# A change to a kernel

A Trainium2 kernel in raw Bass. Each change is traced through the code before it is run; then its result is given, and at the end why.

## The inputs

The reference program's inputs, by name, type and shape:

~~~text
x: float32 [16, 256, 256]
ctx_1024: float32 [16, 256, 256]
L0_attn_W_in: float32 [1024, 256]
L0_attn_b_in: float32 [1024]
L0_attn_conv_w: float32 [512, 1, 4]
L0_attn_conv_b: float32 [512]
L0_attn_W_ssm: float32 [32, 512]
L0_attn_b_ssm: float32 [32]
L0_attn_A: float32 [32, 32]
L0_attn_Bv: float32 [32]
L0_attn_Cv: float32 [32]
L0_attn_Dv: float32 [512]
L0_attn_W_out: float32 [256, 512]
L0_attn_b_out: float32 [256]
L0_xattn_Wq: float32 [256, 256]
L0_xattn_bq: float32 [256]
L0_xattn_Wk: float32 [256, 256]
L0_xattn_bk: float32 [256]
L0_xattn_Wv: float32 [256, 256]
L0_xattn_bv: float32 [256]
L0_xattn_Wo: float32 [256, 256]
L0_xattn_bo: float32 [256]
L0_ffn_Wr: float32 [256, 8]
L0_ffn_W1: float32 [8, 256, 1024]
L0_ffn_W2: float32 [8, 1024, 256]
~~~

## The kernel

This version passes the check below. Parts that the changes do not touch are left out, as marked.

~~~python
from contextlib import ExitStack
import concourse.bass as bass
from concourse import mybir
F32 = mybir.dt.float32
F32R = mybir.dt.float32r
BF16 = mybir.dt.bfloat16
I32 = mybir.dt.int32
U32 = mybir.dt.uint32
ALU = mybir.AluOpType
ACT = mybir.ActivationFunctionType
AX = mybir.AxisListType
P = 128
B, S, D = 16, 256, 256
H, NS, K = 512, 32, 4
NH, HD = 16, 16
E, CAP, F = 8, 640, 1024
NT = B * S
KD = D // P
MH = H // P
EPS = 1e-5
G = 2
NG = B // G
GT = G * S
L = 16
NC = S // L
Q4 = L // 4
FAR = float(1 << 20)
ROW = D + 2
def need(eng, sem, value):
    if isinstance(value, int) and value <= 0:
        return
    eng.wait_ge(sem, value)
class Steps:
    def __init__(self, eng, sem, per_turn, turn):
        self.eng, self.sem, self.per_turn, self.turn, self.n = eng, sem, per_turn, turn, 0
    def done(self, instruction):
        self.n += 1
        instruction.then_inc(self.sem, 1)
# ... lines 39 to 44 stand in the diff
    PARTS = ((HI, HI), (HI, LO), (LO, HI))
    w_raw = T("w_raw", [P, KD, 2, MH, P], F32)
# ... lines 47 to 65 left out
    w_end = T("w_end", [P, Q4, 4, NS], F32)
    w_loc = T("w_loc", [P, Q4, NS], F32)
    w_lag = T("w_lag", [P, 4, 4, NS], F32)
    ends = T("ends", [P, 4, B], F32)
    s_all = T("s_all", [P, 4, B], F32)
    ps_xh = PS("ps_xh", [P, 4, 512], F32)
    ps_gate = PS("ps_gate", [P, 2, 512], F32)
    ps_u = PS("ps_u", [P, 512], F32)
    ps_set = PS("ps_set", [P, 512], F32)
    w_here, x_here, a_here = sem("w_here"), [sem("x_even"), sem("x_odd")], sem("a_here")
    b_here, w_hi, w_lo, x_hi, x_lo = sem("b_here"), sem("w_hi"), sem("w_lo"), sem("x_hi"), sem("x_lo")
    xh_mm, gate_mm, u_mm = sem("xh_mm"), sem("gate_mm"), sem("u_mm")
    init_ready, conv_ready, xh_ready = sem("init_ready"), sem("conv_ready"), sem("xh_ready")
    gate_ready, gated_done, u_ready = sem("gate_ready"), sem("gated_done"), sem("u_ready")
    conv_step, edge_step = sem("conv_step"), sem("edge_step")
# ... lines 81 to 87 stand in the diff
        turned = 3 * NS if level < 4 else P
        return (ps_set[:, 0:n], ps_set[:, P:P + n * NS] if level < 4 else None, ps_set[0:NS, 3 * P:4 * P],
                ps_set[0:NS, turned:turned + NS])
    with nc.Block() as block:
        @block.sync
        def _(sp):
            def load_x(g):
                need(sp, x_lo, g - 1)
                sp.dma_start(x_raw[:, g % 2], dram["x_t"][:, g * GT:(g + 1) * GT].rearrange("(k p) t -> p k t", p=P)
                             ).then_inc(x_here[g % 2], 16)
# ... lines 98 to 102 left out
            sp.dma_start(taps[:], dram["conv_w"]).then_inc(b_here, 16)
            sp.dma_start(a_rep[:, 0, :], dram["a_rep"]).then_inc(a_here, 16)
            sp.dma_start(a_tr[:, 0, :], dram["a_tr"]).then_inc(a_here, 16)
            sp.dma_start(cw[:, 0:1], dram["c_rep"]).then_inc(a_here, 16)
            sp.dma_start(pw[:, 0, :], dram["eye_rep"]).then_inc(a_here, 16)
            sp.dma_start(b_col[:], dram["b_rep"]).then_inc(a_here, 16)
            sp.dma_start(w_ssm[:], dram["w_ssm"].rearrange("(k p) n -> p k n", p=P)).then_inc(a_here, 16)
            sp.dma_start(bias_ssm[:], dram["b_ssm"]).then_inc(a_here, 16)
            for g in range(1, NG):
# ... lines 112 to 121 stand in the diff
                             ).then_inc(c["scan_out"], 16)
        @block.gpsimd
        def _(pool):
            nc.gpsimd.memset(c["blank"][:, 0:D], 0.0).then_inc(c["blank_ready"], 1)
            nc.gpsimd.memset(c["blank"][:, D:ROW], FAR).then_inc(c["blank_ready"], 1)
            for g in range(NG):
                for m in range(MH):
                    pool.wait_ge(xh_ready, MH * g + m + 1)
# ... lines 130 to 135 stand in the diff
                for n, (a, b) in enumerate(PARTS):
                    if g == 0 and half == 1:
# ... lines 138 to 157 left out
            def square(level):
# ... lines 159 to 165 left out
                if mats:
                    pe.matmul(p_p, a_rep[:, cur, :], pw[0:NS, 0:n, :].rearrange("p k n -> p (k n)"),
                              start=True, stop=True, skip_group_check=True)
# ... lines 169 to 174 stand in the diff
                pe.matmul(ps_set[:, 0:P], still, still, start=True, stop=True, skip_group_check=True)
            for g in range(NG):
                need(pe, x_lo, g + 1 if g else 0)
                for m in range(MH):
                    i = MH * g + m
                    need(pe, gate_ready, i - 1)
                    project(ps_gate[:, i % 2, :], 1, g, m).then_inc(gate_mm, 1)
                    need(pe, conv_ready, i - 3)
                    project(ps_xh[:, i % 4, :], 0, g, m).then_inc(xh_mm, 1)
                    if (g, m) in LEVEL_AT:
# ... lines 185 to 195 stand in the diff
            for c4 in range(4):
# ... lines 197 to 211 stand in the diff
        def _(act):
            def split_w(m):
                nc.scalar.copy(w_in[HI][:, :, :, m, :], w_raw[:, :, :, m, :]).then_inc(w_hi, 1)
            def split_x(g):
                act.wait_ge(x_here[g % 2], 16 * (g // 2 + 1))
                need(act, xh_mm, MH * (g - 1))
                nc.scalar.copy(xt[HI][:, g % 2], x_raw[:, g % 2]).then_inc(x_hi, 1)
# ... lines 219 to 235 left out
            for g in range(NG):
                for m in range(MH):
# ... lines 238 to 250 left out
                    if m == 1 and g + 1 < NG:
                        split_x(g + 1)
                    if m == 2 and g > 0:
# ... lines 254 to 259 stand in the diff
                dve.wait_ge(x_hi, g + 1)
                need(dve, xh_mm, MH * (g - 1))
                nc.vector.tensor_tensor(xt[LO][:, g % 2], x_raw[:, g % 2], xt[HI][:, g % 2].bitcast(F32), ALU.subtract
# ... lines 263 to 274 left out
            def power_out(level):
# ... lines 276 to 278 left out
                last = nc.vector.tensor_copy(cw[:, n:2 * n], p_c)
                if level < 4:
                    last = nc.vector.tensor_copy(pw[:, n:2 * n, :].rearrange("p k n -> p (k n)"), p_p)
                if level < LEVELS - 1:
                    nc.vector.tensor_copy(a_rep[:, nxt, :], p_a)
                    last = nc.vector.tensor_copy(a_tr[:, nxt, :], p_t)
                last.then_inc(pow_copied, 1)
            def scan_tables():
# ... lines 287 to 290 left out
                for r in range(4):
                    rows = slice(NS * r, NS * (r + 1))
# ... lines 293 to 298 left out
                    last = nc.vector.tensor_copy(lags[:, r + 1:, 0:L],
# ... lines 300 to 318 left out
            for m in range(MH):
                dve.wait_ge(w_hi, m + 1)
                nc.vector.tensor_tensor(w_in[LO][:, :, :, m, :], w_raw[:, :, :, m, :],
                                        w_in[HI][:, :, :, m, :].bitcast(F32), ALU.subtract).then_inc(w_lo, 1)
            edges()
            for g in range(NG):
                for m in range(MH):
                    convolve(MH * g + m)
                    if (g, m) in LEVEL_AT:
# ... lines 328 to 350 stand in the diff
    SIDES = (0, P // 2)
    HH = NH // 2
    VW = 2 * HD
# ... lines 354 to 366 stand in the diff
    qst = T("qst", [P, 2, NP, S], F32R)
    kst = T("kst", [P, 2, NP, S], F32R)
    vals = T("vals", [P, 2, KT, NH, VW], F32)
# ... lines 370 to 373 left out
    rec = T("rec", [P, NH], F32)
    onrm = T("onrm", [P, KT, D], F32)
# ... lines 376 to 408 stand in the diff
    sent, out_sent = [s["sent0"], s["sent1"]], [s["out_sent0"], s["out_sent1"]]
    KIN, QIN = 4 * 16, 4 * 16
    k_st, q_st = [s["k_st0"], s["k_st1"]], [s["q_st0"], s["q_st1"]]
# ... lines 412 to 423 left out
    def on(n, lag):
        return not isinstance(n, int) or 0 <= n - lag < B
# ... lines 426 to 429 left out
    def settled(eng):
        eng.wait_ge(s["setup_pe"], 1)
    def behind(n, h, slots):
        return (n - 2, h - slots, 2) if h >= slots else (n - 3, h - slots + NH, 3)
    with nc.Block() as block:
        @block.sync
        def _(sp):
            def load_x(j, p):
                settled(sp)
                need(sp, s["x_added"], j)
                sp.dma_start(xres[:], dram["x"][bass.ds(j * S, S), :].rearrange("(t p) d -> p t d", p=P)
                             ).then_inc(x_in[p], 16)
            def load_ctx(j, p):
                settled(sp)
                need(sp, s["k_mm"], j - 1)
                need(sp, s["v_mm"], j - 1)
                sp.dma_start(ctx[:, p], dram["ctx_t"][:, bass.ds(j * S, S)].rearrange("(k p) t -> p k t", p=P)
                             ).then_inc(ctx_in[p], 16)
            def load_s(j, p):
                settled(sp)
# ... lines 450 to 456 stand in the diff
                for side, base in enumerate(SIDES):
                    heads = slice(HH // 2 * side, HH // 2 * (side + 1))
                    for rows, src in ((slice(0, HD), slice(0, HD)), (slice(HD, 3 * HD), slice(0, 2 * HD))):
# ... lines 460 to 471 left out
            def store(j, p, which, split, stored):
                sp.wait_ge(split, j + 1)
# ... lines 474 to 485 stand in the diff
                if on(n, 2):
                    sp.wait_ge(s["m_out"], n - 1)
                    for side, base in enumerate(SIDES):
                        sp.dma_start(qst[base + MR:base + MR + 1, p, :, :].bitcast(F32),
                                     mrow[NP * side:NP * (side + 1), :].bitcast(F32)).then_inc(s["m_in"], 16)
# ... lines 491 to 493 left out
                if on(n, 0):
                    if on(n, 2):
                        for lo in range(2):
                            sp.wait_ge(k_in[p][lo], use(n - 2, KIN, p))
                            sp.wait_ge(q_in[p][lo], use(n - 2, QIN, p))
# ... lines 499 to 505 stand in the diff
                if isinstance(n, int) and n == B + 1:
                    sp.wait_ge(s["y_done"], B)
                    sp.dma_start(c["w1_raw"], dram["w1"][0:D, :].rearrange("(k p) f -> p k f", p=P)).then_inc(c["w1_in"], 16)
                    sp.dma_start(c["w2_raw"], dram["w2"][0:F, :].rearrange("(k p) d -> p k d", p=P)).then_inc(c["w2_in"], 16)
                if on(n, 4):
                    settled(sp)
                    sp.wait_ge(s["out_ready"], n - 3)
# ... lines 513 to 515 left out
            sp.wait_ge(sent[0], B // 2 * KT * 16)
            sp.wait_ge(sent[1], B // 2 * KT * 16)
            for i, done in enumerate(c["rows_first"]):
                tiles = slice(2 * i, min(2 * i + 2, CAP // P))
                sp.dma_start(c["rows"][:, 0, tiles, :],
                             dram["rows"][tiles.start * P:tiles.stop * P, :].rearrange("(t p) r -> p t r", p=P)
                             ).then_inc(done, 16)
            sp.wait_ge(out_sent[0], B // 2 * 16)
# ... lines 524 to 534 stand in the diff
                own = Steps(pool, s["p_step"], 1, j)
                need(pool, s["r1_done"], j)
                own.done(nc.gpsimd.tensor_tensor(c["x2b"][:], xres[:],
                                                c["b_out"][:, None, :].to_broadcast([P, KT, D]), ALU.add))
                nc.gpsimd.tensor_tensor(c["x2b"][:], c["x2b"][:], xres[:], ALU.add).then_inc(s["x_added"], 1)
            def split_lo(j, hi, done):
                pool.wait_ge(hi, j + 1)
                nc.gpsimd.tensor_tensor(half[:, 1], kq[:], half[:, 0].bitcast(F32), ALU.subtract).then_inc(done, 1)
# ... lines 543 to 549 stand in the diff
                    split_lo(n, s["k_hi"], s["k_split"])
                if on(n, 4):
                    pool.wait_ge(s["var3_ready"], n - 3)
                    need(pool, out_sent[p], use(n - 4, 16, p) - 16)
                    nc.gpsimd.tensor_tensor(ve3[:], ve3[:], power[:], ALU.pow).then_inc(s["rstd3"], 1)
                    settled(pool)
                    pool.wait_ge(s["rstd3"], n - 3)
# ... lines 557 to 565 left out
                if on(n, 4):
                    settled(pool)
                    pool.wait_ge(s["dest_ready"], n - 3)
                    pool.wait_ge(s["pay_ready"], n - 3)
# ... lines 570 to 572 left out
                            in_=pay[:, p, t, :], in_offset=None, bounds_check=E * CAP - 1, oob_is_err=False,
                        ).then_inc(sent[p], 16)
# ... lines 575 to 585 stand in the diff
                if on(n, 3) and not late:
                    rstd2(n - 3)
            run(pool, step)
            pool.wait_ge(sent[0], B // 2 * KT * 16)
            pool.wait_ge(sent[1], B // 2 * KT * 16)
        @block.tensor
        def _(pe):
            pe.wait_ge(c["loaded"], 16 * len(c["loads"]))
# ... lines 594 to 601 stand in the diff
                    pe.wait_ge(s["r1_done"], j + 1)
                for k in range(KD):
                    mm = pe.matmul(ps_d[:, m * S:(m + 1) * S], w["k"][:, k, m * P:(m + 1) * P], ctx[:, p, k, :],
                                   start=(k == 0), stop=(k == KD - 1), skip_group_check=True)
                if m == KD - 1:
                    mm.then_inc(s["k_mm"], 1)
# ... lines 608 to 720 left out
            def step(n, p):
                q = 1 - p
                for h in range(NH):
                    if h % 2 == 0 and on(n, 1):
                        scores(n - 1, q, h // 2)
                    j, head, lag = behind(n, h, AL)
# ... lines 727 to 730 left out
                    j, head, lag = behind(n, h, WL)
# ... lines 732 to 749 left out
                        sums_by_query(n - 3, (h - 8) // 2)
                    if h in (8, 9) and on(n, 1):
# ... lines 752 to 758 stand in the diff
                        project_out(n - 3, 1)
                    if h == 15 and on(n, -1):
# ... lines 761 to 799 left out
        def _(act):
# ... lines 801 to 843 left out
            def step(n, p):
                q = 1 - p
                for h in range(NH):
# ... lines 847 to 852 left out
                    if h == 4 and on(n, 0):
                        act.wait_ge(s["x1t_mm"], n + 1)
                        nc.scalar.copy(x1t[:].rearrange("p k t -> p (k t)"), ps_d[:]).then_inc(s["x1t_out"], 1)
                    if h == 6 and on(n, 4):
                        top_off(n - 4)
                    if h == 7 and on(n, 0):
# ... lines 859 to 865 stand in the diff
                    if h == 2 and on(n, 0):
                        act.wait_ge(s["k_mm"], n + 1)
# ... lines 868 to 880 left out
                    j, head, lag = behind(n, h, AL)
# ... lines 882 to 908 left out
            x2_out(Z)
            top_off(Z)
# ... lines 911 to 927 stand in the diff
                    op = nc.vector.bn_stats(st[:, t, :], src[:, t, 0:D])
                op.then_inc(stats_done, 1)
            def mean_var(chain, st, mv, stats_done, batch):
                dve.wait_ge(s["vo_row"], 1)
# ... lines 932 to 940 left out
                    op = nc.vector.tensor_scalar(pay[:, p, t, 0:D], c["r2"][:, t, :], mv2[:, t, 0:1],
                                                 ve2[:, t:t + 1], ALU.subtract, ALU.mult)
# ... lines 943 to 955 left out
                nc.vector.tensor_copy(lg[:].rearrange("p t e -> p (t e)"), ps_e[:, 0:KT * E]).then_inc(s["lg_out"], 1)
# ... lines 957 to 976 left out
                nc.vector.tensor_tensor(carry[:], carry[:], hot[:, 0, :], ALU.add).then_inc(s["place_done"], 1)
            def placed(i):
                dve.wait_ge(s["sel_out"], i + 1)
                nc.vector.tensor_reduce(place[:], sel[:], AX.X, ALU.add).then_inc(s["place_out"], 1)
                dve.wait_ge(s["place_done"], i + 1)
                nc.vector.tensor_tensor(carry[:], carry[:], hot[:, 1, :], ALU.add).then_inc(s["carry_ready"], 1)
# ... lines 983 to 985 left out
                nc.vector.tensor_tensor(slot[:], slot0[:], place[:], ALU.add).then_inc(s["over_out"], 1)
# ... lines 987 to 990 left out
                nc.vector.tensor_tensor(dest[:, p, :], slot[:], over[:], ALU.add).then_inc(s["dest_ready"], 1)
# ... lines 992 to 1000 left out
            def residual2(j):
                dve.wait_ge(s["oproj_mm"], j + 1)
                dve.wait_ge(s["x1_kept"], j + 1)
                nc.vector.tensor_tensor(c["r2"][:], bank(j)[:].rearrange("p (t d) -> p t d", t=KT),
                                        gated[:, 0:KT, bass.ds(j * S, S)], ALU.add).then_inc(s["r2_done"], 1)
                dve.wait_ge(s["r2_done"], j + 1)
                stats(st2, c["r2"], s["stats2"])
            def var2(oc, j):
                mean_var(oc, st2, mv2, s["stats2"], j)
                nc.vector.tensor_scalar(ve2[:], mv2[:, :, 1], EPS, None, ALU.add).then_inc(s["var2_ready"], 1)
# ... lines 1011 to 1016 stand in the diff
                for h in range(NH):
                    if h % 2 == 0 and on(n, 1):
                        dve.wait_ge(s["max_mm"], NP * (n - 1) + h // 2 + 1)
                        nc.vector.tensor_reduce(nmax[:, q, :, :, h // 2].rearrange("p t s -> p s t"), ps_m[:], AX.X, ALU.max,
                                                negate=True).then_inc(s["max_done"], 1)
# ... lines 1022 to 1028 left out
                        top_of(n - 4)
                    if h == 5 and on(n, 4):
# ... lines 1031 to 1037 stand in the diff
                            op = nc.vector.scalar_tensor_tensor(y[:, m, :], sb[:, q], c["d_col"][:, m:m + 1],
                                                                gated[:, m, bass.ds((n + 1) * S, S)], ALU.add, ALU.mult)
                        op.then_inc(s["y_done"], 1)
# ... lines 1041 to 1043 left out
                        slotted(n - 4, p)
                    if h == 10 and on(n, 4):
# ... lines 1046 to 1052 stand in the diff
                                                c["x2b"][:].rearrange("p t d -> p (t d)"), ALU.add
# ... lines 1054 to 1063 stand in the diff
                            op = nc.vector.tensor_scalar(x1[:, t, :], r1[:, t, :], mv1[:, t, 0:1], ve1[:, t:t + 1],
                                                         ALU.subtract, ALU.mult)
                        op.then_inc(s["x1_done"], 1)
# ... lines 1067 to 1071 left out
            rx, ry, rz = (Steps(dve, s["r_step"], 4, i) for i in (X, Y, Z))
            oy, oz = (Steps(dve, s["o_step"], 3, j) for j in (Y, Z))
# ... lines 1074 to 1109 left out
def experts(nc, T, PS, sem, c, dram):
    eye = c["eye"]
    TS = CAP // P
# ... lines 1113 to 1116 left out
    gated = c["gated"]
# ... lines 1118 to 1120 left out
    rows = c["rows"]
# ... lines 1122 to 1126 left out
    power = T("power4", [P, TS], F32)
# ... lines 1128 to 1152 left out
    with nc.Block() as block:
        @block.sync
        def _(sp):
# ... lines 1156 to 1160 left out
            def step(e, p, last=False):
                first = isinstance(e, int) and e == 0
# ... lines 1163 to 1178 left out
        def _(pe):
# ... lines 1180 to 1204 left out
            def down(e, p):
                pe.wait_ge(s["w2_lo"], e + 1)
                for t in range(TS):
                    need(pe, s["res_done"], e * TS + t - 1)
                    for f in range(FT):
                        if t == 0:
                            pe.wait_ge(s["hid_hi"], e * FT + f + 1)
                        pe.matmul(ps_y[:, (p + t) % 2, 0:2 * D], hid[:, HI, f, t * P:(t + 1) * P],
                                  w2[:, p, f].rearrange("p a d -> p (a d)"), start=(f == 0), stop=False,
                                  skip_group_check=True)
# ... lines 1215 to 1263 left out
        def _(dve):
# ... lines 1265 to 1292 left out
            def step(e, p, last=False):
                before = not isinstance(e, int) or e > 0
# ... lines 1295 to 1352 left out
def decoder(nc, dram):
    with ExitStack() as whole:
        def keep(name, shape, dt):
            return whole.enter_context(nc.sbuf_tensor(name, shape, dt))
        def sem(name):
            return whole.enter_context(nc.semaphore(name))
        dram["rows"] = nc.dram_tensor("rows_dram", (E * CAP, ROW), F32, kind="Internal").ap()
# ... lines 1360 to 1367 left out
        with ExitStack() as first_two:
            def hold(name, shape, dt=F32):
                return first_two.enter_context(nc.sbuf_tensor(name, shape, dt))
# ... lines 1371 to 1373 left out
                c["loads"].append((tile[:], source))
                return tile
            c["s_rows"] = hold("s_rows", [4 * B, P])
            dram["scan"] = nc.dram_tensor("scan_dram", (B, S), F32, kind="Internal").ap()
# ... lines 1378 to 1382 left out
            c["w"]["r"] = load("w_r", [P, KD, E], "(k p) n -> p k n", p=P)
            c["bv_rep"] = load("bv_rep", [P, KD, P], "(k p) n -> p k n", p=P)
# ... lines 1385 to 1393 stand in the diff
                        return own.enter_context(nc.sbuf_tensor(name, shape, dt))
                    def bank(name, shape, dt):
# ... lines 1396 to 1443 left out
def kernel(**inputs):
# ... lines 1445 to 1449 left out
    arrays, dram = {}, {}
    for name, v in laid_out(inputs).items():
        arrays["in_" + name] = v
        dram[name] = nc.dram_tensor("in_" + name, v.shape, _mybir.dt.from_np(v.dtype), kind="ExternalInput").ap()
    dram["out"] = nc.dram_tensor("out_rows", (NT, D), _mybir.dt.from_np(_np.dtype("float32")), kind="ExternalOutput").ap()
# ... lines 1455 to 1457 left out
~~~

## The check

Each version is built for the chip and then run in the instruction-level simulator with its race detector on. The run must end, and the outputs must be finite and agree with the reference within bounds. A version can fail by a data race, a semaphore race, a deadlock, NaN or inf, wrong values, a read of memory that it has not written, or a refusal by the build. The simulator fills memory that was never written with NaN and refuses most reads of bytes that still belong to an earlier tile.

## Change 1, to the kernel above

~~~diff
--- before.py
+++ after.py
@@ -39,6 +39,13 @@
         self.eng.wait_ge(self.sem, self.turn * self.per_turn + self.n)
     def end(self):
         assert self.n == self.per_turn, (self.n, self.per_turn)
+ATTENTION_FLAGS = """setup_pool setup_dve setup_pe ones_in vo_row x_in0 x_in1 ctx_in0 ctx_in1 x_added
+        s_in0 s_in1 k_mm v_mm wout_mm x1t_mm q_mm mt_mm y_done k_out q_out k_hi q_hi k_split q_split v_out r1_done var1_ready
+        rstd1 x1_done x1_kept x1t_out m_out k_st0 k_st1 q_st0 q_st1 k_in00 k_in01 k_in10 k_in11 q_in00 q_in01 q_in10 q_in11
+        m_in max_mm max_done att_mm exp_done pv_mm oraw_lo oraw_hi ot_mm on_done ont_mm ont_out oproj_mm r2_done
+        var2_ready rstd2 x2_done x2t_mm x2t_out logit_mm lg_out top_out ntop_out sel_out place_out over_out den_done hot_ready cum_mm carry_ready
+        var3_ready rstd3 dest_ready place_done pay_ready sent0 sent1 out_ready out_sent0 out_sent1
+        d_step o_step r_step p_step stats1 stats2 stats3""".split()
 def mixer_in(nc, T, PS, sem, c, dram):
     gated = c["gated"]
     HI, LO = 0, 1
@@ -81,7 +88,12 @@
     pow_mm, pow_copied, tables, zeroed = sem("pow_mm"), sem("pow_copied"), sem("tables"), sem("zeroed")
     end_mm, ends_ready, s_mm, s_ready = sem("end_mm"), sem("ends_ready"), sem("s_mm"), sem("s_ready")
     st_mm, st_ready = sem("st_mm"), sem("st_ready")
+    s = c["s"]
+    KT = S // P
+    FB = 2
+    ends0, s_all0, s_rows0 = T("ends0", [P, 4, FB], F32), T("s_all0", [P, 4, FB], F32), T("s_rows0", [4 * FB, P], F32)
     LEVELS = 8
+    FIRST_AT = MH * (LEVELS // 2) + 3
     LEVEL_AT = {(level // 2, 2 * (level % 2)): level for level in range(LEVELS)}
     def powers(level):
         n = 1 << level
@@ -112,10 +124,22 @@
                 load_x(g)
             for tile, source in c["loads"]:
                 sp.dma_start(tile, source).then_inc(c["loaded"], 16)
+            sp.dma_start(c["xres"][:], dram["x"][0:S, :].rearrange("(t p) d -> p t d", p=P)).then_inc(s["x_in0"], 16)
+            for p in range(2):
+                sp.dma_start(c["ctx"][:, p], dram["ctx_t"][:, p * S:(p + 1) * S].rearrange("(k p) t -> p k t", p=P)
+                             ).then_inc(s["ctx_in" + str(p)], 16)
             sp.wait_ge(c["blank_ready"], 2)
             sp.dma_start(dram["rows"].rearrange("(t p) r -> p t r", p=P),
                          c["blank"][:, None, :].to_broadcast([P, E * CAP // P, ROW])).then_inc(c["rows_blank"], 16)
             sp.wait_ge(st_ready, 1)
+            for cq in range(4):
+                sp.dma_start(dram["scan0"].rearrange("b (q c i) -> q b c i", q=4, c=4)[cq],
+                             s_rows0[FB * cq:FB * (cq + 1), :].rearrange("p (c n) -> p c n", c=4)[:, :, 0:L]
+                             ).then_inc(c["scan_out"], 16)
+            sp.wait_ge(c["scan_out"], 64)
+            for p in range(2):
+                sp.dma_start(c["sb"][:, p], dram["scan0"][p:p + 1, :].to_broadcast([P, S])).then_inc(s["s_in" + str(p)], 16)
+            sp.wait_ge(st_ready, 2)
             for cq in range(4):
                 sp.dma_start(dram["scan"].rearrange("b (q c i) -> q b c i", q=4, c=4)[cq],
                              c["s_rows"][B * cq:B * (cq + 1), :].rearrange("p (c n) -> p c n", c=4)[:, :, 0:L]
@@ -130,6 +154,18 @@
                     pool.wait_ge(gate_ready, MH * g + m + 1)
                     nc.gpsimd.tensor_tensor(gated[:, m, g * GT:(g + 1) * GT], xh[:, g % 2, m, :], sgate[:, m, :],
                                             ALU.mult).then_inc(gated_done, 1)
+                    if (g, m) == (NG - 1, 0):
+                        pool.wait_ge(c["loaded"], 16 * len(c["loads"]))
+                        pool.wait_ge(s["x_in0"], 16)
+                        nc.gpsimd.tensor_tensor(c["x2b"][:], c["xres"][:],
+                                                c["b_out"][:, None, :].to_broadcast([P, KT, D]), ALU.add
+                                                ).then_inc(s["p_step"], 1)
+                        pool.wait_ge(s["p_step"], 1)
+                        nc.gpsimd.tensor_tensor(c["x2b"][:], c["x2b"][:], c["xres"][:], ALU.add).then_inc(s["x_added"], 1)
+            nc.gpsimd.memset(c["power"][:], -0.5).then_inc(s["setup_pool"], 1)
+            pool.wait_ge(s["setup_pool"], 1)
+            pool.wait_ge(s["var1_ready"], 1)
+            nc.gpsimd.tensor_tensor(c["ve1"][:], c["ve1"][:], c["power"][:], ALU.pow).then_inc(s["rstd1"], 1)
         @block.tensor
         def _(pe):
             def project(out, half, g, m):
@@ -169,6 +205,34 @@
                 pe.matmul(p_a, a_tr[:, cur, :], a_rep[:, cur, :], start=True, stop=True, skip_group_check=True)
                 pe.matmul(p_t, a_rep[:, cur, 0:NS], a_tr[:, cur, :], start=True, stop=True,
                           skip_group_check=True).then_inc(pow_mm, 1)
+            def first_ends():
+                pe.wait_ge(u_ready, 1)
+                pe.wait_ge(tables, 1)
+                for q in range(Q4):
+                    mm = pe.matmul(ps_set[:, 0:NC * FB], w_end[:, q].rearrange("p r n -> p (r n)"), u[:, q, :, 0:FB],
+                                   start=(q == 0), stop=(q == Q4 - 1), skip_group_check=True)
+                mm.then_inc(end_mm, 1)
+            def first_scan():
+                uc = u[:].rearrange("p q (cq c4) b -> p q c4 cq b", c4=4)
+                pe.wait_ge(ends_ready, 1)
+                for c4 in range(4):
+                    for q in range(Q4):
+                        pe.matmul(ps_set[NS * c4:NS * (c4 + 1), 128:128 + 4 * FB], w_loc[:, q, :], uc[:, q, c4, :, 0:FB],
+                                  start=(q == 0), stop=False, skip_group_check=True)
+                for lag in range(4):
+                    mm = pe.matmul(ps_set[:, 128 + lag * FB:128 + 4 * FB], w_lag[:, lag].rearrange("p c n -> p (c n)"),
+                                   ends0[:, 0:4 - lag, :].rearrange("p c b -> p (c b)"),
+                                   start=False, stop=(lag == 3), skip_group_check=True)
+                mm.then_inc(s_mm, 1)
+            def first_out(t):
+                if t == 0:
+                    pe.wait_ge(st_ready, 1)
+                    pe.wait_ge(s["y_done"], 1)
+                for m in range(MH):
+                    mm = pe.matmul(ps_set[:, t * D:(t + 1) * D], c["y"][:, m, t * P:(t + 1) * P], c["w"]["out"][:, m, :],
+                                   start=(m == 0), stop=(m == MH - 1), skip_group_check=True)
+                if t == KT - 1:
+                    mm.then_inc(s["wout_mm"], 1)
             pe.wait_ge(zeroed, 2)
             still = w_lag[:, 0].rearrange("p b n -> p (b n)")
             for _ in range(10):
@@ -185,11 +249,22 @@
                         square(LEVEL_AT[g, m])
                     if m == 1 and g > 0:
                         inject(g - 1)
+                    if i == FIRST_AT:
+                        first_ends()
+                    if i == FIRST_AT + 3:
+                        first_scan()
+                    if i == FIRST_AT + 6:
+                        pe.wait_ge(s_ready, 1)
+                        pe.wait_ge(c["loaded"], 16 * len(c["loads"]))
+                        pe.transpose(ps_set[0:4 * FB, 256:256 + P], s_all0[:].rearrange("p c b -> p (c b)"), c["eye"][:]
+                                     ).then_inc(st_mm, 1)
+            first_out(0)
             inject(NG - 1)
+            first_out(1)
             pe.wait_ge(u_ready, NG)
-            pe.wait_ge(tables, 1)
+            pe.wait_ge(gate_ready, MH * NG)
             for q in range(Q4):
-                mm = pe.matmul(ps_set[:, 0:NC * B], w_end[:, q].rearrange("p r n -> p (r n)"),
+                mm = pe.matmul(ps_gate[:, 0, 0:NC * B], w_end[:, q].rearrange("p r n -> p (r n)"),
                                u[:, q].rearrange("p c b -> p (c b)"), start=(q == 0), stop=(q == Q4 - 1))
             mm.then_inc(end_mm, 1)
             uc = u[:].rearrange("p q (cq c4) b -> p q c4 cq b", c4=4)
@@ -197,15 +272,13 @@
                 for q in range(Q4):
                     pe.matmul(ps_xh[NS * c4:NS * (c4 + 1), 0, 0:4 * B], w_loc[:, q, :], uc[:, q, c4],
                               start=(q == 0), stop=False, skip_group_check=True)
-            pe.wait_ge(ends_ready, 1)
+            pe.wait_ge(ends_ready, 2)
             for lag in range(4):
                 mm = pe.matmul(ps_xh[:, 0, lag * B:4 * B], w_lag[:, lag].rearrange("p c n -> p (c n)"),
                                ends[:, 0:4 - lag, :].rearrange("p c b -> p (c b)"),
                                start=False, stop=(lag == 3), skip_group_check=True)
             mm.then_inc(s_mm, 1)
-            pe.wait_ge(s_ready, 1)
-            pe.wait_ge(gate_ready, MH * NG)
-            pe.wait_ge(c["loaded"], 16 * len(c["loads"]))
+            pe.wait_ge(s_ready, 2)
             pe.transpose(ps_gate[0:4 * B, 0, 0:P], s_all[:].rearrange("p c b -> p (c b)"), c["eye"][:]
                          ).then_inc(st_mm, 1)
         @block.scalar
@@ -254,6 +327,12 @@
                         inject_out(g - 1)
             xh_of(MH * NG - 1)
             inject_out(NG - 1)
+            act.wait_ge(c["loaded"], 16 * len(c["loads"]))
+            nc.scalar.mul(c["w"]["q"][:], c["w"]["q"][:], HD ** -0.5).then_inc(c["scaled"], 1)
+            nc.scalar.mul(c["bq"][:], c["b_q"][:], HD ** -0.5).then_inc(c["scaled"], 1)
+            nc.scalar.copy(c["tri_b"][:], c["tri"][:]).then_inc(c["scaled"], 1)
+            nc.scalar.copy(c["ones_b"][:], c["ones"][:]).then_inc(c["scaled"], 1)
+            nc.scalar.copy(c["ones_r"][:], c["ones"][0:NH * S // P, :]).then_inc(c["scaled"], 1)
         @block.vector
         def _(dve):
             def split_x(g):
@@ -328,23 +407,63 @@
                         power_out(LEVEL_AT[g, m])
                     if m == 1 and g + 1 < NG:
                         split_x(g + 1)
-                if g == LEVELS // 2:
+                    if MH * g + m == FIRST_AT:
+                        dve.wait_ge(end_mm, 1)
+                        for c4 in range(4):
+                            rows = slice(NS * c4, NS * (c4 + 1))
+                            last = nc.vector.tensor_copy(ends0[rows], ps_set[rows, 0:NC * FB].rearrange(
+                                "p (cq c4 b) -> p c4 cq b", c4=4, b=FB)[:, c4])
+                        last.then_inc(ends_ready, 1)
+                    if MH * g + m == FIRST_AT + 3:
+                        dve.wait_ge(s_mm, 1)
+                        nc.vector.tensor_copy(s_all0[:], ps_set[:, 128:128 + 4 * FB].rearrange("p (c b) -> p c b", b=FB)
+                                              ).then_inc(s_ready, 1)
+                    if MH * g + m == FIRST_AT + 6:
+                        dve.wait_ge(st_mm, 1)
+                        nc.vector.tensor_copy(s_rows0[:], ps_set[0:4 * FB, 256:256 + P]).then_inc(st_ready, 1)
+                    if (g, m) == (NG - 1, 2):
+                        dve.wait_ge(s["s_in0"], 16)
+                        dve.wait_ge(gated_done, MH)
+                        for mm in range(MH):
+                            op = nc.vector.scalar_tensor_tensor(c["y"][:, mm, :], c["sb"][:, 0], c["d_col"][:, mm:mm + 1],
+                                                                gated[:, mm, 0:S], ALU.add, ALU.mult)
+                        op.then_inc(s["y_done"], 1)
+                if g == LEVELS // 2 - 1:
                     scan_tables()
-            dve.wait_ge(end_mm, 1)
+            dve.wait_ge(s["wout_mm"], 1)
+            dve.wait_ge(s["x_added"], 1)
+            nc.vector.tensor_tensor(c["r1"][:].rearrange("p t d -> p (t d)"), ps_set[:],
+                                    c["x2b"][:].rearrange("p t d -> p (t d)"), ALU.add).then_inc(s["r1_done"], 1)
+            dve.wait_ge(s["r1_done"], 1)
+            for t in range(KT):
+                op = nc.vector.bn_stats(c["st1"][:, t, :], c["r1"][:, t, 0:D])
+            op.then_inc(s["stats1"], 1)
+            dve.wait_ge(s["stats1"], 1)
+            for t in range(KT):
+                op = nc.vector.bn_aggr(c["mv1"][:, t, :], c["st1"][:, t, :])
+            op.then_inc(s["d_step"], 1)
+            dve.wait_ge(s["d_step"], 1)
+            nc.vector.tensor_scalar(c["ve1"][:], c["mv1"][:, :, 1], EPS, None, ALU.add).then_inc(s["var1_ready"], 1)
+            dve.wait_ge(end_mm, 2)
             for c4 in range(4):
                 rows = slice(NS * c4, NS * (c4 + 1))
-                last = nc.vector.tensor_copy(ends[rows], ps_set[rows, 0:NC * B].rearrange(
+                last = nc.vector.tensor_copy(ends[rows], ps_gate[rows, 0, 0:NC * B].rearrange(
                     "p (cq c4 b) -> p c4 cq b", c4=4, b=B)[:, c4])
             last.then_inc(ends_ready, 1)
-            dve.wait_ge(s_mm, 1)
+            dve.wait_ge(s["rstd1"], 1)
+            for t in range(KT):
+                op = nc.vector.tensor_scalar(c["x1"][:, t, :], c["r1"][:, t, :], c["mv1"][:, t, 0:1], c["ve1"][:, t:t + 1],
+                                             ALU.subtract, ALU.mult)
+            op.then_inc(s["x1_done"], 1)
+            dve.wait_ge(s_mm, 2)
             nc.vector.tensor_copy(s_all[:], ps_xh[:, 0, 0:4 * B].rearrange("p (c b) -> p c b", b=B)).then_inc(s_ready, 1)
-            dve.wait_ge(st_mm, 1)
+            dve.wait_ge(st_mm, 2)
             nc.vector.tensor_copy(c["s_rows"][:], ps_gate[0:4 * B, 0, 0:P]).then_inc(st_ready, 1)
-            dve.wait_ge(st_ready, 1)
+            dve.wait_ge(st_ready, 2)
             dve.wait_ge(gated_done, MH * NG)
 def attend(nc, T, PS, sem, c, dram):
     gated = c["gated"]
-    w, eye, ones = c["w"], c["eye"], c["ones"]
+    w, eye, bq, tri, ones_b = c["w"], c["eye"], c["bq"], c["tri_b"], c["ones_b"]
     KT = S // P
     MR = 3 * HD
     NP = NH // 2
@@ -354,13 +473,6 @@
     AL, WL = 4, 5
     PV = 4
     NG4 = NH // PV
-    SCALE = HD ** -0.5
-    xres = T("xres", [P, KT, D], F32)
-    ctx = T("ctx", [P, 2, KD, S], F32)
-    sb = T("sb", [P, 2, S], F32)
-    y = T("y", [P, MH, S], F32)
-    r1 = T("r1", [P, KT, D], F32)
-    x1 = T("x1", [P, KT, D], F32)
     x1t = T("x1t", [P, KD, S], F32)
     kq = T("kq", [P, KD, S], F32)
     half = T("half", [P, 2, KD, S], F32R)
@@ -376,33 +488,23 @@
     ont = T("ont", [P, KD, S], F32)
     x2t = T("x2t", [P, KD, S], F32)
     pay = T("pay", [P, 2, KT, ROW], F32)
-    st1, mv1, ve1 = T("st1", [P, KT, 6], F32), T("mv1", [P, KT, 2], F32), T("ve1", [P, KT], F32)
+    xres, ctx, sb, y, r1, x1, st1, mv1, ve1, power = (c[n] for n in "xres ctx sb y r1 x1 st1 mv1 ve1 power".split())
     st2, mv2, ve2 = T("st2", [P, KT, 6], F32), T("mv2", [P, KT, 2], F32), T("ve2", [P, KT], F32)
     st3, mv3, ve3 = T("st3", [P, KT, 6], F32), T("mv3", [P, KT, 2], F32), T("ve3", [P, KT], F32)
-    power = T("power", [P, KT], F32)
     lg, top, where = T("lg", [P, KT, E], F32), T("top", [P, KT, 8], F32), T("where", [P, KT, 8], U32)
     ntop, den, expert = T("ntop", [P, KT], F32), T("den", [P, KT], F32), T("expert", [P, KT], F32)
     el = T("el", [P, KT, E], F32)
     hot, carry = T("hot", [P, KT, E], BF16), T("carry", [P, E], BF16)
-    tri, ones_b = T("tri", [P, P], BF16), T("ones_b", [P, P], BF16)
     sel, place = T("sel", [P, KT, E], F32), T("place", [P, KT], F32)
     over, slot0, slot = T("over", [P, KT], F32), T("slot0", [P, KT], F32), T("slot", [P, KT], F32)
     dest = T("dest", [P, 2, KT], I32)
-    bq = T("bq", [P, KD], F32)
     ps_m = PS("ps_m", [P, 2, KT, S], F32)
     ps_a = PS("ps_a", [P, 2, KT, S], F32)
     ps_o = PS("ps_o", [P, 4, S], F32)
     ps_d = PS("ps_d", [P, 512], F32)
     ps_e = PS("ps_e", [P, 512], F32)
     hscr = c["hscr"]
-    names = """setup_pool setup_dve setup_pe vo_row x_in0 x_in1 ctx_in0 ctx_in1 x_added
-        s_in0 s_in1 k_mm v_mm wout_mm x1t_mm q_mm mt_mm y_done k_out q_out k_hi q_hi k_split q_split v_out r1_done var1_ready
-        rstd1 x1_done x1_kept x1t_out m_out k_st0 k_st1 q_st0 q_st1 k_in00 k_in01 k_in10 k_in11 q_in00 q_in01 q_in10 q_in11
-        m_in max_mm max_done att_mm exp_done pv_mm oraw_lo oraw_hi ot_mm on_done ont_mm ont_out oproj_mm r2_done
-        var2_ready rstd2 x2_done x2t_mm x2t_out logit_mm lg_out top_out ntop_out sel_out place_out over_out den_done hot_ready cum_mm carry_ready
-        var3_ready rstd3 dest_ready place_done pay_ready sent0 sent1 out_ready out_sent0 out_sent1
-        d_step o_step r_step p_step stats1 stats2 stats3""".split()
-    s = {n: sem(n) for n in names}
+    s = c["s"]
     x_in, ctx_in = [s["x_in0"], s["x_in1"]], [s["ctx_in0"], s["ctx_in1"]]
     s_in = [s["s_in0"], s["s_in1"]]
     k_in, q_in = ([[s[n + str(b) + str(lo)] for lo in range(2)] for b in range(2)] for n in ("k_in", "q_in"))
@@ -450,7 +552,7 @@
                 need(sp, s["y_done"], j - 1)
                 sp.dma_start(sb[:, p], dram["scan"][bass.ds(j, 1), :].to_broadcast([P, S])).then_inc(s_in[p], 16)
             def keys_in(j, p, lo):
-                sp.wait_ge(s["setup_pool"], 3)
+                settled(sp)
                 need(sp, s["att_mm"], (j - 2) * NP + NP // 2 * (lo + 1))
                 sp.wait_ge(k_st[lo], 16 * j + 16)
                 pairs = slice(NP // 2 * lo, NP // 2 * (lo + 1))
@@ -474,12 +576,13 @@
                 for m in range(KD):
                     sp.dma_start(hscr[p, which, m].rearrange("(c d) h t -> (d h) c t", c=2),
                                  half[:, :, m, :].bitcast(F32)).then_inc(stored[m], 16)
-            sp.wait_ge(c["scan_out"], 64)
-            load_s(0, 0)
-            load_x(0, 0)
-            load_ctx(0, 0)
+            for base in SIDES:
+                sp.dma_start(kst[base + MR:base + MR + 1, :, :, :].rearrange("o b k t -> o (b k t)").bitcast(F32),
+                             c["ones_r"][:].bitcast(F32)).then_inc(s["ones_in"], 16)
+            sp.wait_ge(c["scan_out"], 128)
             def step(n, p):
-                if on(n, -2):
+                first = isinstance(n, int) and n < 0
+                if on(n, -2) and not first:
                     load_s(n + 2, p)
                 if on(n, 0) and on(n, -1):
                     load_x(n + 1, 1 - p)
@@ -499,7 +602,7 @@
                     store(n, p, 0, s["k_split"], k_st)
                     store(n, p, 1, s["q_split"], q_st)
                     keys_in(n, p, 0)
-                if on(n, 0) and on(n, -1):
+                if on(n, 0) and on(n, -1) and not (isinstance(n, int) and n == 0):
                     load_ctx(n + 1, 1 - p)
                 if on(n, 0):
                     queries_in(n, p, 0)
@@ -524,11 +627,6 @@
             sp.wait_ge(out_sent[1], B // 2 * 16)
         @block.gpsimd
         def _(pool):
-            nc.gpsimd.memset(power[:], -0.5).then_inc(s["setup_pool"], 1)
-            pool.wait_ge(s["setup_pool"], 1)
-            for base in SIDES:
-                nc.gpsimd.memset(kst[base + 2 * HD:base + 4 * HD, :, :, :].bitcast(F32), 1.0).then_inc(s["setup_pool"], 1)
-            pool.wait_ge(s["setup_pool"], 3)
             pool.wait_ge(c["rows_blank"], 16)
             def residual(j, p):
                 pool.wait_ge(x_in[p], use(j, 16, p))
@@ -543,7 +641,6 @@
             def rstd2(j):
                 pool.wait_ge(s["var2_ready"], j + 1)
                 nc.gpsimd.tensor_tensor(ve2[:], ve2[:], power[:], ALU.pow).then_inc(s["rstd2"], 1)
-            residual(0, 0)
             def step(n, p):
                 q = 1 - p
                 if on(n, 0):
@@ -575,11 +672,12 @@
                 if on(n, 0) and on(n, -1):
                     residual(n + 1, q)
                 if on(n, -1):
-                    pool.wait_ge(s["var1_ready"], n + 2)
-                    nc.gpsimd.tensor_tensor(ve1[:], ve1[:], power[:], ALU.pow).then_inc(s["rstd1"], 1)
-                    pool.wait_ge(s["x1_done"], n + 2)
                     if isinstance(n, int) and n == -1:
                         pool.wait_ge(s["vo_row"], 1)
+                    else:
+                        pool.wait_ge(s["var1_ready"], n + 2)
+                        nc.gpsimd.tensor_tensor(ve1[:], ve1[:], power[:], ALU.pow).then_inc(s["rstd1"], 1)
+                    pool.wait_ge(s["x1_done"], n + 2)
                     nc.gpsimd.tensor_tensor(gated[:, 0:KT, bass.ds((n + 1) * S, S)], x1[:],
                                             c["b_o"][:, None, :].to_broadcast([P, KT, D]), ALU.add
                                             ).then_inc(s["x1_kept"], 1)
@@ -594,8 +692,10 @@
             for k in range(KD):
                 mm = pe.matmul(ps_d[:, 0:D], c["bv_rep"][:, k, :], w["o"][:, k, :], start=(k == 0), stop=(k == KD - 1))
             mm.then_inc(s["setup_pe"], 1)
-            pe.wait_ge(s["setup_dve"], 6)
-            pe.wait_ge(s["setup_pool"], 3)
+            pe.wait_ge(s["setup_dve"], 2)
+            pe.wait_ge(c["scaled"], 5)
+            pe.wait_ge(s["vo_row"], 1)
+            pe.wait_ge(s["ones_in"], 32)
             def keys(j, p, m):
                 if m == 0:
                     pe.wait_ge(ctx_in[p], use(j, 16, p))
@@ -752,7 +852,7 @@
                         values(n - 1, q, h - 8, n if on(n, 0) else None)
                     if h == 12 and on(n, 3):
                         turn_normed(n - 3)
-                    if h in (11, 13) and on(n, -1):
+                    if h in (11, 13) and on(n, -1) and not (isinstance(n, int) and n < 0):
                         mixer_out(n + 1, (h - 11) // 2)
                     if h == 14 and on(n, 3):
                         project_out(n - 3, 0)
@@ -859,7 +959,7 @@
                         act.wait_ge(s["q_mm"], n + 1)
                         act.wait_ge(s["k_split"], n + 1)
                         if isinstance(n, int) and n == 0:
-                            act.wait_ge(s["setup_dve"], 6)
+                            act.wait_ge(c["scaled"], 5)
                         add_bias(bq, s["q_out"])
                     if h == 7 and on(n, 4):
                         gate_sum(n - 4)
@@ -911,17 +1011,13 @@
             gate_sum(Z)
         @block.vector
         def _(dve):
+            dve.wait_ge(c["loaded"], 16 * len(c["loads"]))
+            dve.wait_ge(s["setup_pe"], 1)
+            nc.vector.tensor_tensor(c["b_o"][:], c["b_o"][:], ps_d[:, 0:D], ALU.add).then_inc(s["vo_row"], 1)
             nc.vector.memset(vals[:, :, :, :, HD:VW], 1.0).then_inc(s["setup_dve"], 1)
             nc.vector.memset(carry[:], 0.0).then_inc(s["setup_dve"], 1)
-            dve.wait_ge(c["loaded"], 16 * len(c["loads"]))
-            nc.vector.tensor_scalar(w["q"][:], w["q"][:], SCALE, None, ALU.mult).then_inc(s["setup_dve"], 1)
-            nc.vector.tensor_scalar(bq[:], c["b_q"][:], SCALE, None, ALU.mult).then_inc(s["setup_dve"], 1)
-            nc.vector.tensor_copy(tri[:], c["tri"][:]).then_inc(s["setup_dve"], 1)
-            nc.vector.tensor_copy(ones_b[:], ones[:]).then_inc(s["setup_dve"], 1)
-            dve.wait_ge(s["setup_pe"], 1)
-            nc.vector.tensor_tensor(c["b_o"][:], c["b_o"][:], ps_d[:, 0:D], ALU.add).then_inc(s["vo_row"], 1)
-            dve.wait_ge(s["setup_dve"], 6)
-            dve.wait_ge(s["setup_pool"], 3)
+            dve.wait_ge(s["setup_dve"], 2)
+            dve.wait_ge(c["scaled"], 5)
             dve.wait_ge(s["vo_row"], 1)
             def stats(st, src, stats_done):
                 for t in range(KT):
@@ -1011,6 +1107,7 @@
             def step(n, p):
                 q = 1 - p
                 j, i = n - 3, n - 4
+                first = isinstance(n, int) and n < 0
                 dc = Steps(dve, s["d_step"], 1, n + 1)
                 oc = Steps(dve, s["o_step"], 3, j)
                 rc = Steps(dve, s["r_step"], 4, i)
@@ -1031,7 +1128,7 @@
                         hot_of(rc, n - 4)
                     if h == 7 and on(n, 4):
                         picked(n - 4)
-                    if h == 7 and on(n, -1):
+                    if h == 7 and on(n, -1) and not first:
                         dve.wait_ge(s_in[q], use(n + 1, 16, q))
                         need(dve, s["wout_mm"], n + 1)
                         for m in range(MH):
@@ -1046,7 +1143,7 @@
                         sent_to(n - 4, p)
                     if h in (9, 11) and on(n, 3):
                         normed(oc, n - 3, (h - 9) // 2)
-                    if h == 13 and on(n, -1):
+                    if h == 13 and on(n, -1) and not first:
                         dve.wait_ge(s["wout_mm"], n + 2)
                         dve.wait_ge(s["x_added"], n + 2)
                         nc.vector.tensor_tensor(r1[:].rearrange("p t d -> p (t d)"), ps_d[:],
@@ -1054,10 +1151,10 @@
                                                 ).then_inc(s["r1_done"], 1)
                         dve.wait_ge(s["r1_done"], n + 2)
                         stats(st1, r1, s["stats1"])
-                    if h == 13 and on(n, -1):
+                    if h == 13 and on(n, -1) and not first:
                         mean_var(dc, st1, mv1, s["stats1"], n + 1)
                         nc.vector.tensor_scalar(ve1[:], mv1[:, :, 1], EPS, None, ALU.add).then_inc(s["var1_ready"], 1)
-                    if h == 14 and on(n, -1):
+                    if h == 14 and on(n, -1) and not first:
                         dve.wait_ge(s["rstd1"], n + 2)
                         need(dve, s["x1_kept"], n + 1)
                         for t in range(KT):
@@ -1385,9 +1482,19 @@
             for n, width in (("ones", P), ("tri", P), ("kinds", E), ("tokens", NT // P),
                              ("b_out", D), ("b_o", D), ("d_col", MH), ("b_k", KD), ("b_q", KD)):
                 c[n] = load(n, [P, width])
-            for n in ("loaded", "blank_ready", "rows_blank", "scan_out"):
+            for n, shape, dt in (("bq", [P, KD], F32), ("tri_b", [P, P], BF16), ("ones_b", [P, P], BF16),
+                                 ("ones_r", [NH * S // P, P], F32R)):
+                c[n] = hold(n, shape, dt)
+            for n in ("loaded", "blank_ready", "rows_blank", "scan_out", "scaled"):
                 c[n] = sem(n)
-            for part, before in ((mixer_in, {}), (attend, {"x2b": [P, S // P, D], "r2": [P, S // P, D],
+            KT = S // P
+            for n, shape in (("xres", [P, KT, D]), ("ctx", [P, 2, KD, S]), ("sb", [P, 2, S]), ("y", [P, MH, S]),
+                             ("r1", [P, KT, D]), ("x1", [P, KT, D]), ("x2b", [P, KT, D]), ("st1", [P, KT, 6]),
+                             ("mv1", [P, KT, 2]), ("ve1", [P, KT]), ("power", [P, KT])):
+                c[n] = hold(n, shape)
+            dram["scan0"] = nc.dram_tensor("scan0_dram", (2, S), F32, kind="Internal").ap()
+            c["s"] = {n: sem(n) for n in ATTENTION_FLAGS}
+            for part, before in ((mixer_in, {}), (attend, {"r2": [P, S // P, D],
                                                           "twice": [P, 2, S // P, D]})):
                 with ExitStack() as own:
                     def tile(name, shape, dt):
~~~

### Trace

1. Hunks in order:
- Attention semaphore names become the module string `ATTENTION_FLAGS`, with `ones_in` added.
- `mixer_in` gains `ends0`, `s_all0`, `s_rows0` and `FIRST_AT`.
- SP loads `xres`, both `ctx` slots and, through `scan0`, both `sb` slots early.
- Pool builds `x2b`, sets `power` and raises `ve1` to -0.5.
- PE gains `first_ends`, `first_scan`, a small transpose and `first_out`, all in `ps_set`; the full end product moves to `ps_gate` bank 0.
- ACT writes scaled `w["q"]`, `bq`, `tri_b`, `ones_b`, `ones_r`.
- DVE computes `y`, `r1`, `mv1`, `ve1`, `x1` for batch 0; `scan_tables` runs one group earlier.
- `attend` takes these from `c`, fills the ones row of `kst` by DMA, and skips batch 0 at n = -1.
- `decoder` holds the moved tiles, `scan0` and the semaphores.

2. Trip numbers. NG = 8, MH = 4, so i runs 0 to 31. `FIRST_AT = 4 * 4 + 3 = 19`, that is (4,3); 22 is (5,2), 25 is (6,1). Level 7 sits at (3,2). `if g == LEVELS // 2 - 1: scan_tables()` runs after DVE finishes g = 3, hence after `power_out(7)`. All powers exist by then. The interior waits of `scan_tables` are left out, but `tables` still follows it on DVE.

3. Is `ps_set` free at i = 19? The last square is level 7 and its reader `power_out(7)` precedes `scan_tables`; PE waits `tables` 1. `first_ends` also waits `u_ready` 1, which is group 0, batches 0 and 1, exactly `u[:, q, :, 0:FB]`. Output is 16*2 = 32 columns. DVE at 19 waits `end_mm` 1 and copies `[32,4,2]` four times, then `ends_ready` 1. PE writes the bank next at i = 22 behind `pe.wait_ge(ends_ready, 1)`, so no PE write meets that read.

4. Accumulation bits in `first_scan`. Each c4 writes quadrant c4, columns 128 to 136, with `start=(q == 0)`. As the Trainium skill's PSUM page states, that clears the bank's bits on that quadrant only, and the write sets those of its columns. Only one group is open per quadrant. The lag products then write all 128 partitions with `start=False`, widths 8, 6, 4, 2; `ends0[:, 0:4 - lag, :]` has the same widths. They add where bits are set. Correct.

5. Remaining `ps_set` traffic. DVE at 22 waits `s_mm` 1, then `s_ready` 1; PE at 25 waits `s_ready` 1, transposes `[128,8]` to rows 0:8, columns 256:384. DVE copies and sets `st_ready` 1. `first_out(0)` waits `st_ready` 1. Its columns 0:256 are complete before `first_out(1)` clears bits for 256:512, so the clear harms nothing: data stays. DVE reads all 512 after `wout_mm` 1.

6. Can these waits form a cycle? SP issues `load_x(7)` after `x_lo` 6, which DVE gives at (4,1), i = 17; the loads, `xres` and `ctx` follow, and `blank_ready` comes from Pool's first two memsets. PE at 25 waits `loaded`, needing only SP. DVE at 25 runs `split_x(7)` first, which waits `x_hi` 8 from ACT; ACT needs `xh_mm` 24, and PE has passed 24. DVE at (7,2) waits `s_in0`, which follows `st_ready` 1 given at 25 and `scan_out` 64. `first_out` waits `y_done`, already given. Pool at (7,0) waits `loaded` and `x_in0`, both from SP before its `st_ready` wait. No cycle in the printed lines.

7. Does DVE read `d_col` at (7,2) before it is loaded? DVE has no `loaded` wait of its own there. It passed `dve.wait_ge(st_mm, 1)` at 25, and PE issues that transpose only after its own `loaded` wait. Ordered through PE. `gated_done` 4 covers all m of group 0, and Pool's later writes go to other token columns.

8. Tail. Is `ps_gate` bank 0 free? PE waits `gate_ready` 32, all evacuations. DVE reads it into `ends` after `end_mm` 2; the transpose into the same bank waits `s_ready` 2, which follows `ends_ready` 2. `ps_xh` bank 0 still follows `u_ready` 8. DVE waits `wout_mm` (PE does not wait on it), then gives `var1_ready`; Pool answers with `rstd1`; DVE meanwhile gives `ends_ready` 2. This ends. The read-after-write pairs `r1`, `st1`, `mv1` each have a wait on `r1_done`, `stats1`, `d_step`.

9. Counter carry-over. After the mixer: `s_in0`=`s_in1`=16, `ctx_in0`=`ctx_in1`=16, `x_in0`=16, and `x_added`, `y_done`, `wout_mm`, `r1_done`, `stats1`, `d_step`, `p_step`, `var1_ready`, `rstd1`, `x1_done` are 1. At n = 0, `Steps(dve, s["d_step"], 1, n + 1)` waits 1 + 1 = 2: right. Residual j = 1 waits `p_step` 2. `load_s(2, 0)` needs `y_done` 1. `load_s(1)` and `load_ctx(1)` are both skipped. A middle trip n = 5 loads scan row 7 into p = 1 after `y_done` 6: unchanged. `scan_out` reaches 64 before the next four are issued, then 128.

10. `Steps.end()` asserts the count. At n = -1 `dc` gets no `done`. Whether an `end()` on `dc` is called there lies in left-out lines; the printed ones show none, so nothing can be concluded.

11. Batch 0 in `attend`. Pool at n = -1 waits `vo_row` and `x1_done` 1, then writes `gated` columns 0:256; the `y` read of those ended in the previous block. DVE's `x1` at n = 0 needs `x1_kept` 1. PE writes `ps_d` again only after `vo_row`.

12. The ones row. The old memset covered rows base+32 to base+63; now only row base+48 is written, 4096 elements from `[32, 128]`, also 4096. Do rows 49 to 63 get read? The printed writer of `qst` beyond the heads fills only `base + MR`, matching a contraction of 49 rows; the score lines are left out. PE waits `ones_in` 32. Source and destination shapes differ, `[32, 128]` against `[1, 4096]`; the `mrow` copy also feeds one partition from a slice of several rows, though its exact shape is unseen.

13. Removed waits. `setup_pool` 3 and `setup_dve` 6 vanish from each printed place: SP, Pool, PE, ACT, DVE. The replacements are `scaled` 5 (five ACT increments), `setup_dve` 2 (two memsets), `vo_row`, `ones_in` 32 on PE and `settled(sp)` on SP. `ones_r` is written before the block ends. All new operands are legal: Pool touches only SBUF, and DVE has one PSUM input.

14. Resources. PSUM stays at 4 + 2 + 1 + 1 = 8 banks. About 92 attention semaphores stand beside 30 mixer ones. The moved SBUF tiles add near 18 KiB to the mixer; its total cannot be formed.

15. Weighing. No fault appears on the printed lines. The riskiest new access is `first_out` overwriting `ps_set` and reading `y`, closed by `pe.wait_ge(st_ready, 1)` and `pe.wait_ge(s["y_done"], 1)`. What stays open is the mismatched DMA shape, `end()` and mixer space, all of which would be build refusals. The version is expected to pass.

Verdict before the run: it passes the check (chance of passing: 74 in 100).

### Result

The version passed the check.

## Why change 1 passed

A near version failed with a data race:

~~~text
PsumBankConflict: PSUM bank conflict (core 0): PE WRITE(ps_set) and the earlier DVE READ(ps_set) both use PSUM bank 7, partitions 0-31, and nothing orders them: the earlier instruction is DVE instruction #164 and engine PE is only synchronized with DVE instructions through #163.
Prior Instruction I-1577 : DVE TensorCopy wait:S[end0_mm]>=1 out=[dt.float32@ends0_set:[[8, 32], [1, 8]]] in=[dt.float32@ps_set_set:[[512, 32], [8, 4], [1, 2]]] 
[cut]
~~~

From that version to this one (the hunks that bear on the fault; 12 others are left out):

~~~diff
--- before.py
+++ after.py
@@ -215,20 +212,20 @@
                     mm = pe.matmul(ps_set[:, 0:NC * FB], w_end[:, q].rearrange("p r n -> p (r n)"), u[:, q, :, 0:FB],
                                    start=(q == 0), stop=(q == Q4 - 1), skip_group_check=True)
-                mm.then_inc(end0_mm, 1)
+                mm.then_inc(end_mm, 1)
             def first_scan():
                 uc = u[:].rearrange("p q (cq c4) b -> p q c4 cq b", c4=4)
+                pe.wait_ge(ends_ready, 1)
                 for c4 in range(4):
                     for q in range(Q4):
                         pe.matmul(ps_set[NS * c4:NS * (c4 + 1), 128:128 + 4 * FB], w_loc[:, q, :], uc[:, q, c4, :, 0:FB],
                                   start=(q == 0), stop=False, skip_group_check=True)
-                pe.wait_ge(ends0_ready, 1)
                 for lag in range(4):
                     mm = pe.matmul(ps_set[:, 128 + lag * FB:128 + 4 * FB], w_lag[:, lag].rearrange("p c n -> p (c n)"),
                                    ends0[:, 0:4 - lag, :].rearrange("p c b -> p (c b)"),
                                    start=False, stop=(lag == 3), skip_group_check=True)
-                mm.then_inc(s0_mm, 1)
+                mm.then_inc(s_mm, 1)
             def first_out(t):
                 if t == 0:
-                    pe.wait_ge(st0_ready, 1)
+                    pe.wait_ge(st_ready, 1)
                     pe.wait_ge(s["y_done"], 1)
                 for m in range(MH):
@@ -412,17 +409,17 @@
                         split_x(g + 1)
                     if MH * g + m == FIRST_AT:
-                        dve.wait_ge(end0_mm, 1)
+                        dve.wait_ge(end_mm, 1)
                         for c4 in range(4):
                             rows = slice(NS * c4, NS * (c4 + 1))
                             last = nc.vector.tensor_copy(ends0[rows], ps_set[rows, 0:NC * FB].rearrange(
                                 "p (cq c4 b) -> p c4 cq b", c4=4, b=FB)[:, c4])
-                        last.then_inc(ends0_ready, 1)
+                        last.then_inc(ends_ready, 1)
                     if MH * g + m == FIRST_AT + 3:
-                        dve.wait_ge(s0_mm, 1)
+                        dve.wait_ge(s_mm, 1)
                         nc.vector.tensor_copy(s_all0[:], ps_set[:, 128:128 + 4 * FB].rearrange("p (c b) -> p c b", b=FB)
-                                              ).then_inc(s0_ready, 1)
+                                              ).then_inc(s_ready, 1)
                     if MH * g + m == FIRST_AT + 6:
-                        dve.wait_ge(st0_mm, 1)
-                        nc.vector.tensor_copy(s_rows0[:], ps_set[0:4 * FB, 256:256 + P]).then_inc(st0_ready, 1)
+                        dve.wait_ge(st_mm, 1)
+                        nc.vector.tensor_copy(s_rows0[:], ps_set[0:4 * FB, 256:256 + P]).then_inc(st_ready, 1)
                     if (g, m) == (NG - 1, 2):
                         dve.wait_ge(s["s_in0"], 16)
~~~

The easiest place to break was PE's return to `ps_set` in `first_scan`. DVE copies the `first_ends` result out of columns 0:32 in four quadrant copies, and PE then writes columns 128:136 of the same bank. `pe.wait_ge(ends_ready, 1)` now stands before the `w_loc` loop. `last.then_inc(ends_ready, 1)` sits on the fourth copy, so all four reads precede the first write.

The near version had `pe.wait_ge(ends0_ready, 1)` only after that loop, ahead of the lag products. That guarded the operand `ends0`, not the bank. The message names DVE's copy into `ends0` with wait `end0_mm>=1` and 32 partitions, 0-31: the c4 = 0 copy. PE was synchronized only through #163, one short of #164. The PE instruction is cut; likely it is the first `w_loc` matmul, which writes that quadrant.

The rule comes from the message, which reports by bank and partitions. The Trainium skill's PSUM page agrees: different addresses in one bank and quadrant still collide, with an error and wrong data on a chip (not run). The other printed changes make the first scan share the semaphores of the full one, and 12 hunks are left out; the run shows only that they do no harm here.

The trace in hindsight. The forecast was right. Step 3 decided it: "PE writes the bank next at i = 22 behind `pe.wait_ge(ends_ready, 1)`" is exactly the order the near version lacked. Step 15 named `first_out` as riskiest instead, though step 3 had already closed the real place. One phrase in step 6 is too strong: `y_done` need not be "already given" when PE reaches `first_out`, since the printed PE waits up to i = 31 ask only for `gate_ready` 30 and `conv_ready` 28, while DVE gives `y_done` at (7,2). PE then simply waits, and no cycle follows. Recounted: 92 attention and 30 printed mixer semaphores, 8 PSUM banks, 4096 elements on each side of the ones row. The pass settles, for this check, the `end()` doubt of step 10, the DMA shapes of step 12 and the mixer space of step 14. Steps 2, 10 and 12 touched left-out lines, and the 49-row contraction in step 12 is a guess from the `base + MR` writer.

To carry over. When a change puts several small matmul results in one PSUM bank, check that PE waits for the last reader of the bank's partitions before its first write there, even to other columns, and not merely before the matmul that uses the copied data.
